# A change to a kernel

A Trainium2 kernel in raw Bass. Each change is traced through the code before it is run; then its result is given, and at the end why.

## The inputs

From the reference program:

~~~python
kernel_name = 'mk_flamingo_gated_d2_seqx_r4_58bd3a'
~~~

The reference program's inputs, by name, type and shape:

~~~text
x: float32 [8, 100, 512]
ctx_2048: float32 [8, 361, 512]
g_xattn: float32 [2]
g_ffn: float32 [2]
L0_xattn_wq: float32 [512, 2048]
L0_xattn_wk: float32 [512, 512]
L0_xattn_wv: float32 [512, 512]
L0_xattn_wo: float32 [2048, 512]
L0_xattn_wk_ctx: float32 [512, 512]
L0_xattn_wv_ctx: float32 [512, 512]
L0_xattn_q_norm_w: float32 [128]
L0_xattn_k_norm_w: float32 [128]
L0_ffn_w_fc: float32 [1280, 512]
L0_ffn_w_proj: float32 [512, 1280]
L1_xattn_Wq: float32 [512, 512]
L1_xattn_bq: float32 [512]
L1_xattn_Wkv: float32 [512, 1024]
L1_xattn_bkv: float32 [1024]
L1_xattn_Wp: float32 [512, 512]
L1_xattn_bp: float32 [512]
L1_ffn_gate_w: float32 [16, 512]
L1_ffn_w1: float32 [16, 512, 352]
L1_ffn_w2: float32 [16, 352, 512]
L1_ffn_sw1: float32 [1, 512, 352]
L1_ffn_sw2: float32 [1, 352, 512]
~~~

## The kernel

This version passes the check below. Parts that the changes do not touch are left out, as marked.

~~~python
from contextlib import ExitStack
import concourse.bass as bass
from concourse import mybir
F32 = mybir.dt.float32
F32R = mybir.dt.float32r
BF16 = mybir.dt.bfloat16
ALU = mybir.AluOpType
ACT = mybir.ActivationFunctionType
AX = mybir.AxisListType.X
NB, T, D = 8, 100, 512
SC = 361
KC = D // 128
# ... lines 13 to 15 left out
HQ, HKV, HD = 16, 4, 128
# ... lines 17 to 28 left out
NE, EH = 16, 352
# ... lines 30 to 36 left out
def layer0_attention(nc, env, x, ctxT, wq, wk, wv, wo, wkc, wvc, qw, kw, cos, sin, gates):
    X, ident, gate = env["X"], env["ident"], env["gate"]
    with ExitStack() as ctx:
        def sb(name, shape, dt=F32):
            return ctx.enter_context(nc.sbuf_tensor("a_" + name, shape, dt))
        def ps(name, shape, dt=F32):
            return ctx.enter_context(nc.psum_tensor("a_" + name, shape, dt))
        def sem(name):
            return ctx.enter_context(nc.semaphore("a_" + name))
        wq_sb = sb("wq", [128, KC, HQ * HD])
        wk_sb, wv_sb = sb("wk", [128, KC, HKV * HD]), sb("wv", [128, KC, HKV * HD])
        wkc_hl, wvc_hl = sb("wkc", [128, 2, KC, HKV * HD], F32R), sb("wvc", [128, 2, KC, HKV * HD], F32R)
# ... lines 49 to 54 stand in the diff
        cos_sb, sin_sb = sb("cos", [T, HD]), sb("sin", [T, HD])
        qw_sb, kw_sb = sb("qw", [T, HD]), sb("kw", [128, HD])
# ... lines 57 to 76 left out
        wkc_raw = v_sb[:]
# ... lines 78 to 80 left out
        pT = [ps(f"pT{i}", [128, 512]) for i in range(2)]
        pR = [ps(f"pR{i}", [128, 512]) for i in range(2)]
        pV, pY = ps("pV", [128, 512]), ps("pY", [128, 512])
        x_in, wkc_in, wq_in, wk_in, wv_in, wvc_in, wo_in, small_in = (
            sem(n) for n in ("x_in", "wkc_in", "wq_in", "wk_in", "wv_in", "wvc_in", "wo_in", "small_in"))
        ctx_in = sem("ctx_in")
        const_ready, mask_ready = sem("const_ready"), sem("mask_ready")
        ctx_hi, ctx_split = sem("ctx_hi"), sem("ctx_split")
        w_hi, w_split = sem("w_hi"), sem("w_split")
        var_ready, std_ready, xn_ready = sem("var_ready"), sem("std_ready"), sem("xn_ready")
        piece_full = sem("piece_full")
# ... lines 92 to 105 left out
        SLOT = {0: XT, 1: 1, 3: 2, 5: 3, 7: 4, 9: 5, 11: 6, 13: 7, 15: 8}
        START = (("q", 0), ("q", 1), ("v", VS), ("q", 2), ("v", V0), ("q", 3), ("v", V0 + 1), ("v", V0 + 2))
# ... lines 108 to 119 stand in the diff
                sp.wait_ge(turn_full, TURNS * b - TURNS + 8)
                sp.dma_start(ctx_raw, ctxT[b]).then_inc(ctx_in, 16)
        @block.gpsimd
        def _(pool):
            make_identity(pool, nc, ident, const_ready)
            nc.gpsimd.memset(mask[:], 0.0)
            nc.gpsimd.memset(identb[:], 0.0)
            pool.drain()
            nc.gpsimd.affine_select(out=mask[:], in_=mask[:], compare_op=ALU.is_ge, fill=NEG, base=0,
                                    pattern=[[-1, T]], channel_multiplier=1)
            nc.gpsimd.affine_select(out=identb[:], in_=identb[:], compare_op=ALU.not_equal, fill=1.0, base=0,
                                    pattern=[[-1, T]], channel_multiplier=1).then_inc(mask_ready, 1)
        @block.tensor
        def _(pe):
            def piece(u, j, first=False):
# ... lines 135 to 141 left out
                if j == XT:
                    pe.wait_ge(xn_ready, u + 1)
                    for c in range(KC):
                        mm = nc.tensor.transpose(out[:, c * T:(c + 1) * T], xn[:, c * 128:(c + 1) * 128],
                                                 ident[0:T, 0:T])
# ... lines 147 to 162 left out
                if j < KS:
                    pe.wait_ge(wq_in, 16)
                    rhs = [wq_sb[:, c, (j - 1) * 512:j * 512] for c in range(KC)]
                else:
                    w_sb, w_in = (wk_sb, wk_in) if j == KS else (wv_sb, wv_in)
# ... lines 168 to 172 left out
            def turns_and_values(b):
                pe.wait_ge(piece_dve, DVEP * b + KS)
                for what, g in START:
# ... lines 176 to 179 left out
                    for r in range(REP):
                        h = REP * g + r
                        mm = nc.tensor.transpose(pT[g % 2][:, r * T:(r + 1) * T], qr[:, h * HD:(h + 1) * HD],
                                                 ident[0:T, 0:T])
                    mm.then_inc(turn_full, 1)
                pe.wait_ge(k_scaled, b + 1)
                for g in range(HKV):
                    pe.wait_ge(turn_free, TURNS * b + 4 + g + 1)
                    for c in range(4):
                        n = ROWS0[c]
                        mm = nc.tensor.transpose(pT[g % 2][:, OFF0[c]:OFF0[c] + n], kr[0:n, c, g * HD:(g + 1) * HD],
                                                 ident[0:n, 0:n])
# ... lines 192 to 201 left out
            def turn_probs(b, h):
                pe.wait_ge(p_ready, HQ * b + h + 1)
                pe.wait_ge(turn_free, TURNS * b + 8 + h + 1)
                for c in range(4):
                    n = ROWS0[c]
                    mm = nc.tensor.transpose(pT[h % 2][0:n, c * T:(c + 1) * T], P[:, h % 3, OFF0[c]:OFF0[c] + n],
                                             ident[0:T, 0:T])
# ... lines 209 to 240 left out
            pe.sem_inc(pv_full, 2)
# ... lines 242 to 248 left out
        @block.scalar
        def _(act):
# ... lines 251 to 257 left out
            def context_hi(u):
                act.wait_ge(ctx_in, 16 * (u + 1))
# ... lines 260 to 263 left out
            def batch(b, more):
                for what, g in START:
                    if what == "v":
                        if g == VS:
                            act.wait_ge(piece_dve, DVEP * b + DVEP)
                            nc.scalar.activation(qsr[:], qss[:], ACT.Sqrt, bias=eps_rms[0:T, :])
                            nc.scalar.activation(ksr[:], kss[:], ACT.Sqrt, bias=eps_rms[:, :]).then_inc(sqrt_done, 1)
# ... lines 271 to 281 left out
                for i in range(HQ + 2):
                    if i < HQ:
                        act.wait_ge(nm_ready, HQ * b + i + 1)
                        nc.scalar.activation(P[:, i % 3, :], pS[i % 2][0:T, 0:KEYS0], ACT.Exp, bias=nm[:, i:i + 1],
# ... lines 286 to 290 left out
                    if i >= 2:
# ... lines 292 to 294 left out
                            act.wait_ge(pv_full, HKV * b + h // REP + 1)
                        nc.scalar.copy(PTs[:, h // REP % 2, :, h % REP * T:(h % REP + 1) * T],
# ... lines 297 to 312 stand in the diff
        @block.vector
        def _(dve):
            def normalise(b):
                nc.vector.tensor_scalar(xn[:], X[0:T, b, :], mv[:, b, 0:1], rstd[:, b, :], ALU.subtract, ALU.mult)\
# ... lines 317 to 324 left out
            def rotate(dst, j, c_ap, s_ap):
# ... lines 326 to 334 left out
                nc.vector.tensor_tensor(dst, t1[:], t2[:], ALU.add).then_inc(piece_dve, 1)
# ... lines 336 to 358 left out
            def batch(b, more):
                dve.wait_ge(sqrt_done, b + 1)
                nc.vector.reciprocal(kscale[:], ksr[:])
                nc.vector.reciprocal(qscale[:], qsr[:])
# ... lines 363 to 375 left out
                for i in range(HQ + 5):
# ... lines 377 to 382 left out
                    if 1 <= i <= HQ:
                        h = i - 1
                        dve.wait_ge(exp_done, 2 + HQ * b + h + 1)
                        nc.vector.reciprocal(rden[:, h:h + 1], den[:, h:h + 1])
# ... lines 387 to 400 left out
                                                  pV[:, 0:REP * T].rearrange("p (r t) -> p r t", r=REP))\
                                .then_inc(av_done, 1)
# ... lines 403 to 408 stand in the diff
            nc.vector.memset(eps_rms[:], HD * EPS_RMS)
# ... lines 410 to 432 stand in the diff
                if j == KS:
                    context_lo(0)
# ... lines 435 to 441 stand in the diff
            batch(NB - 1, False)
def layer0_ffn(nc, env, w_fcT, w_projT):
    X, ident, gate = env["X"], env["ident"], env["gate"]
    N = HALF * T
    with ExitStack() as ctx:
        def sb(name, shape, dt=F32):
            return ctx.enter_context(nc.sbuf_tensor("b_" + name, shape, dt))
        def ps(name, shape, dt=F32):
            return ctx.enter_context(nc.psum_tensor("b_" + name, shape, dt))
        def sem(name):
            return ctx.enter_context(nc.semaphore("b_" + name))
        wf, wp = sb("wf", [128, KC * FH]), sb("wp", [128, FC * D])
        below = sb("below", [128, KC * FH], BF16)
        qf, qp = sb("qf", [128, KC, FH], F32R), sb("qp", [128, FC, D], F32R)
# ... lines 456 to 462 stand in the diff
        relu, hid = sb("relu", [128, 2, N]), sb("hid", [128, 2, N])
        hp = sb("hp", [128, 2, FC, N], F32R)
# ... lines 465 to 471 left out
        var_ready, std_ready, xn_ready, x_full = sem("var_ready"), sem("std_ready"), sem("xn_ready"), sem("x_full")
# ... lines 473 to 475 left out
        o_full, o_done = sem("o_full"), sem("o_done")
        FPARTS, PPARTS = 2, 5
        block = ctx.enter_context(nc.Block())
        @block.sync
        def _(sp):
            for i, (dst, src) in enumerate(((wf, w_fcT), (wp, w_projT))):
                sp.dma_start(dst[:].rearrange("p (c n) -> p c n", n=src.shape[1]),
                             src.rearrange("(c p) n -> p c n", p=128)).then_inc(w_in[i], 16)
        @block.tensor
        def _(pe):
            for b in range(NB):
                pe.wait_ge(xn_ready, b + 1)
                if b >= 2:
                    pe.wait_ge(xlo_ready, b - 1)
                for c in range(KC):
                    mm = nc.tensor.transpose(pX[b % 2][:, c * T:(c + 1) * T], xn[:, b % 2, c * 128:(c + 1) * 128],
                                             ident[0:T, 0:T])
                mm.then_inc(x_full, 1)
            pe.wait_ge(ones_ready, 1)
            def total(i):
                pe.wait_ge(abs_done, i + 1)
                nc.tensor.matmul(pM[i][:, 0:1], ones[:], rowsum[:, i:i + 1], start=True, stop=True).then_inc(sum_full, 1)
            total(0)
            pe.wait_ge(xlo_ready, NB)
            for f in range(2):
                for m in range(FC):
                    at = FC * f + m
                    pe.wait_ge(q_ready, FPARTS if m >= FC // FPARTS else 1)
                    if at >= 2:
                        pe.wait_ge(relu_ready, at - 1)
                    for k, (p, c) in enumerate((p, c) for p in range(2) for c in range(KC)):
                        mm = nc.tensor.matmul(pH[m % 2][:, 0:N], qf[:, c, m * 128:(m + 1) * 128],
                                              xp[:, p, c, f * N:(f + 1) * N], start=(k == 0), stop=(k == 2 * KC - 1))
                    mm.then_inc(h_full, 1)
                    if at == 1:
                        total(1)
                pe.wait_ge(q_ready, FPARTS + PPARTS)
                pe.wait_ge(lo_ready, FC * (f + 1))
                for j in range(HALF):
                    if HALF * f + j >= 2:
                        pe.wait_ge(o_done, HALF * f + j - 1)
                    for k, (m, p) in enumerate((m, p) for m in range(FC) for p in range(2)):
                        mm = nc.tensor.matmul(pO[j % 2][0:T, :], hp[:, p, m, j * T:(j + 1) * T], qp[:, m, :],
                                              start=(k == 0), stop=(k == 2 * FC - 1))
                    mm.then_inc(o_full, 1)
        @block.scalar
        def _(act):
            act.wait_ge(var_ready, 1)
            nc.scalar.activation(std[:], mv[:, :, 1:2], ACT.Sqrt, bias=eps[:]).then_inc(std_ready, 1)
            for b in range(NB):
                act.wait_ge(x_full, b + 1)
                nc.scalar.copy(xp[:, 0, :, b * T:(b + 1) * T], pX[b % 2][:, 0:KC * T].rearrange("p (c t) -> p c t", c=KC))\
                    .then_inc(xhi_ready, 1)
            for i, w in enumerate((wf, wp)):
                act.wait_ge(w_in[i], 16)
                if i:
                    act.drain()
                nc.scalar.activation(absw[:], w[:], ACT.Abs, accum_out=rowsum[:, i:i + 1]).then_inc(abs_done, 1)
            for f in range(2):
                for m in range(FC + 1):
                    at = FC * f + m
                    if m < FC:
                        act.wait_ge(h_full, at + 1)
                        nc.scalar.activation(relu[:, m % 2, :], pH[m % 2][:, 0:N], ACT.Relu).then_inc(relu_ready, 1)
                    if m >= 1:
                        if at >= 3:
                            act.wait_ge(lo_ready, at - 2)
                        nc.scalar.activation(hid[:, (m - 1) % 2, :], relu[:, (m - 1) % 2, :], ACT.Square)
                        nc.scalar.activation(hp[:, 0, m - 1, :], relu[:, (m - 1) % 2, :], ACT.Square).then_inc(hi_ready, 1)
                    act.drain()
        @block.vector
# ... lines 547 to 557 stand in the diff
            dve.drain()
            def normalise(b):
                if b >= 2:
                    dve.wait_ge(x_full, b - 1)
                nc.vector.tensor_scalar(xn[:, b % 2, :], X[0:T, b, :], mv[:, b, 0:1], rstd[:, b, :],
# ... lines 563 to 590 left out
            for f in range(2):
# ... lines 592 to 604 left out
                if f == 0:
# ... lines 606 to 609 left out
                    nc.vector.tensor_tensor(scale[:], scale[:], gate[:, 2:3], ALU.mult)
                    dve.drain()
                for j in range(HALF):
                    dve.wait_ge(o_full, HALF * f + j + 1)
                    nc.vector.scalar_tensor_tensor(X[0:T, HALF * f + j, :], pO[j % 2][0:T, :], scale[0:T, :],
                                                   X[0:T, HALF * f + j, :], ALU.mult, ALU.add).then_inc(o_done, 1)
def fake_quant_steps(nc, dve, absmax, step, inv, group_scale=1.0):
    nc.vector.tensor_scalar(step, absmax, group_scale / 127.0, 1e-8, ALU.mult, ALU.max)
    dve.drain()
    nc.vector.reciprocal(inv, step)
# ... lines 620 to 623 left out
def layer1_context(nc, env, ctxT, Wkv, bkv):
    X, mv, rstd = env["X"], env["mv"], env["rstd"]
    K3T, V, vstep = env["K3T"], env["V"], env["vstep"]
    NCH = NB * NC
    with ExitStack() as ctx:
        def sb(name, shape, dt=F32):
            return ctx.enter_context(nc.sbuf_tensor("c_" + name, shape, dt))
        def ps(name, shape, dt=F32):
            return ctx.enter_context(nc.psum_tensor("c_" + name, shape, dt))
        def sem(name):
            return ctx.enter_context(nc.semaphore("c_" + name))
        scratch = env["scratch"]
# ... lines 636 to 639 left out
        bias = sb("bias", [128, 2 * D])
# ... lines 641 to 645 left out
        stats, std, eps = sb("stats", [T, 6]), sb("std", [T, NB, 1]), sb("eps", [T, 1])
        identb = env["identb"]
# ... lines 648 to 651 left out
        ctx_in = [sem("ctx_in0"), sem("ctx_in1")]
# ... lines 653 to 660 left out
        var_ready, std_ready = sem("var_ready"), sem("std_ready")
        block = ctx.enter_context(nc.Block())
# ... lines 663 to 673 left out
        @block.sync
        def _(sp):
            sp.dma_start(ctx_sb[0], ctxT[0]).then_inc(ctx_in[0], 16)
            sp.dma_start(wkv, Wkv.rearrange("(c p) n -> p c n", p=128)).then_inc(w_in, 16)
            sp.dma_start(ctx_sb[1], ctxT[1]).then_inc(ctx_in[1], 16)
            sp.dma_start(bias[:], bkv.partition_broadcast(128)).then_inc(bias_in, 16)
            with sp.Fori(1, NB // 2) as w:
                for i in range(2):
                    sp.wait_ge(kv_full, BODY * w - BODY + NC * (i + 1))
                    sp.dma_start(ctx_sb[i], ctxT[2 * w + i]).then_inc(ctx_in[i], 16)
        @block.gpsimd
        def _(pool):
            nc.gpsimd.memset(identb[:], 0.0)
            pool.drain()
            nc.gpsimd.affine_select(out=identb[:], in_=identb[:], compare_op=ALU.not_equal, fill=1.0, base=0,
                                    pattern=[[-1, 128]], channel_multiplier=1).then_inc(ident_ready, 1)
            pool.wait_ge(vmax_ready, 1)
            nc.gpsimd.partition_all_reduce(vall[:], vmax[:], 128, bass.bass_isa.ReduceOp.max).then_inc(vall_ready, 1)
        @block.tensor
        def _(pe):
            def turn(w, k):
                n = CROWS[k % NC]
                pe.wait_ge(lo_ready, 1 + BODY * w + k + 1)
                pe.wait_ge(copied, 2 * (BODY * w + k) + 2)
                for j in range(2):
                    out = pT[k % 2][j][:].bitcast(BF16)
                    for r in range(8):
                        mm = nc.tensor.transpose(out[0:96, r * 128:r * 128 + n], k3[0:n, k % 2, 8 * j + r, :],
                                                 identb[0:n, 0:n])
                mm.then_inc(turned, 1)
            pe.sem_inc(turned, 2)
            pe.wait_ge(w_in, 16)
            pe.wait_ge(ident_ready, 1)
            def step(w, k):
                if k < BODY:
                    i, c = k // NC, k % NC
                    n = CROWS[c]
                    if c == 0:
                        pe.wait_ge(ctx_in[i], 16 * (w + 1))
                    pe.wait_ge(kv_read, BODY * w + k + 1)
                    for half, out in ((0, pK[k % 2]), (1, pV[k % 2])):
                        for d in range(KC):
                            mm = nc.tensor.matmul(out[0:n, :], ctx_sb[i][:, d, COFF[c]:COFF[c] + n],
                                                  wkv[:, d, half * D:(half + 1) * D], start=(d == 0), stop=(d == KC - 1))
                    mm.then_inc(kv_full, 1)
                if exists(w, k - 2):
                    turn(w, k - 2)
            chunks(pe, step, 2)
        @block.scalar
        def _(act):
            act.sem_inc(copied, 4)
            act.wait_ge(var_ready, 1)
            nc.scalar.activation(std[:], mv[:, :, 1:2], ACT.Sqrt, bias=eps[:]).then_inc(std_ready, 1)
            def step(w, k):
                if exists(w, k - 2):
                    q = k - 2
                    n = CROWS[q % NC]
                    act.wait_ge(turned, 2 + BODY * w + q + 1)
                    at = 2 * SC * w + SC * (q // NC) + COFF[q % NC]
                    for j in range(2):
                        nc.scalar.copy(K3T[:, 8 * j:8 * j + 8, bass.ds(at, n)],
                                       pT[q % 2][j][:].bitcast(BF16).rearrange("p (r t) -> p r t", t=128)[0:96, :, 0:n])\
                            .then_inc(copied, 1)
                if k < BODY:
                    n = CROWS[k % NC]
                    act.wait_ge(kq_ready, BODY * w + k + 1)
                    act.wait_ge(turned, BODY * w + k + 1)
                    nc.scalar.copy(k3[0:n, k % 2, :, 0:D1], kq[0:n, :].rearrange("p (h d) -> p h d", d=D1))\
                        .then_inc(hi_ready, 1)
                    act.wait_ge(kv_read, 2 + BODY * w + k + 1)
                    act.wait_ge(lo_ready, BODY * w + k + 1)
                    nc.scalar.activation(absv[0:n, :], Vf[0:n, 2 * NC * w + k, :], ACT.Abs).then_inc(abs_ready, 1)
                    act.wait_ge(rest_ready, BODY * w + k + 1)
                    nc.scalar.copy(k3[0:n, k % 2, :, D1:2 * D1], rest[0:n, :].rearrange("p (h d) -> p h d", d=D1))\
                        .then_inc(mid_ready, 1)
            chunks(act, step, 2)
        @block.vector
        def _(dve):
            dve.sem_inc(kv_read, 2)
            dve.sem_inc(lo_ready, 1)
            nc.vector.memset(eps[:], EPS_LN)
# ... lines 755 to 757 left out
            for b in range(NB):
                nc.vector.bn_stats(stats[:], X[0:T, b, :])
                dve.drain()
                nc.vector.bn_aggr(mv[:, b, :], stats[:])
                dve.drain()
            dve.sem_inc(var_ready, 1)
            dve.wait_ge(std_ready, 1)
            nc.vector.reciprocal(rstd[:], std[:])
            def step(w, k):
                q = k - 1
                m = CROWS[q % NC]
                if k < BODY:
                    n = CROWS[k % NC]
                    dve.wait_ge(kv_full, BODY * w + k + 1)
                    nc.vector.tensor_tensor(kb[0:n, :], pK[k % 2][0:n, :], bias[0:n, 0:D], ALU.add)
# ... lines 773 to 776 left out
                if k < BODY:
# ... lines 778 to 786 left out
                    nc.vector.tensor_tensor(Vf[0:n, 2 * NC * w + k, :], pV[k % 2][0:n, :], bias[0:n, D:2 * D], ALU.add)\
# ... lines 788 to 799 left out
            dve.sem_inc(vmax_ready, 1)
# ... lines 801 to 804 left out
            with dve.Fori(0, NB) as b:
                at = NC * b
                v = Vf[:, bass.ds(at, 2), :]
                w = Vf[0:last, bass.ds(at + 2, 1), :]
# ... lines 809 to 811 left out
                nc.vector.tensor_scalar(V[:, bass.ds(at, 2), :], v, MAGIC, -MAGIC, ALU.add, ALU.add)
                nc.vector.tensor_scalar(V[0:last, bass.ds(at + 2, 1), :], w, MAGIC, -MAGIC, ALU.add, ALU.add)
                dve.drain()
def layer1_attention(nc, env, Wq, bq, Wp, bp):
    X, gate, ident, identb, mv, rstd = (env[k] for k in ("X", "gate", "ident", "identb", "mv", "rstd"))
    K3T, V, vstep = env["K3T"], env["V"], env["vstep"]
# ... lines 818 to 825 left out
    with ExitStack() as ctx:
        def sb(name, shape, dt=F32):
            return ctx.enter_context(nc.sbuf_tensor("d_" + name, shape, dt))
        def ps(name, shape, dt=F32):
            return ctx.enter_context(nc.psum_tensor("d_" + name, shape, dt))
        def sem(name):
            return ctx.enter_context(nc.semaphore("d_" + name))
        wq, wp = sb("wq", [128, KC, D]), sb("wp", [128, KC, D])
# ... lines 834 to 837 left out
        qnew, qstep, nqstep = sb("qnew", [T, H1]), sb("qstep", [T, H1]), sb("nqstep", [T, H1])
        q3 = sb("q3", [T, H1, 3, D1], BF16)
# ... lines 840 to 846 stand in the diff
        IT = sb("IT", [128, 2, NCH, T], BF16)
        O, On, OT, y = sb("O", [T, D]), sb("On", [T, D]), sb("OT", [128, KC, T]), sb("y", [T, D])
# ... lines 849 to 859 left out
        o_done, O_ready = sem("o_done"), sem("O_ready")
        OT_ready = sem("OT_s")
        block = ctx.enter_context(nc.Block())
# ... lines 863 to 891 left out
        @block.sync
        def _(sp):
            sp.dma_start(wq[:], Wq.rearrange("(c p) n -> p c n", p=128)).then_inc(w_in, 16)
            sp.dma_start(bq_sb[:], bq.partition_broadcast(T)).then_inc(bias_in, 16)
            sp.dma_start(bp_sb[:], bp.partition_broadcast(T)).then_inc(bias_in, 16)
            sp.dma_start(wp[:], Wp.rearrange("(c p) n -> p c n", p=128)).then_inc(w_in, 16)
        @block.tensor
        def _(pe):
# ... lines 900 to 903 left out
            def turn_x(at, base, t):
                bank = take(at, base, "x")
                pe.wait_ge(xn_ready, t + 1)
                for c in range(KC):
                    mm = nc.tensor.transpose(pT[bank][:, c * T:(c + 1) * T], xn[:, c * 128:(c + 1) * 128], ident[0:T, 0:T])
                mm.then_inc(t_full[bank], 1)
            def project(at, base, name, part, lhs, w):
                a, b = COLS[part]
# ... lines 912 to 915 left out
            def project_q(at, base, t, part):
                if part == 0:
                    pe.wait_ge(xnT_ready, t + 1)
                project(at, base, f"q{part}", part, xnT, wq)
# ... lines 920 to 928 left out
            def turn_O(at, base, t, name="o"):
                pe.wait_ge(O_ready, t + 1)
                bank = take(at, base, name)
                for c in range(KC):
                    mm = nc.tensor.transpose(pT[bank][:, c * T:(c + 1) * T], On[:, c * 128:(c + 1) * 128], ident[0:T, 0:T])
                mm.then_inc(t_full[bank], 1)
            def project_O(at, base, t, part, name="y"):
                if part == 0:
                    pe.wait_ge(OT_ready, t + 1)
                project(at, base, f"{name}{part}", part, OT, wp)
# ... lines 939 to 978 left out
            def tile(t, first, more):
# ... lines 980 to 990 left out
                if not more:
                    turn_O(at, base, t, "last_o")
                    for part in range(3):
                        project_O(at, base, t, part, "last_y")
# ... lines 995 to 997 left out
            for part in range(3):
                project_q(at, 0, 0, part)
# ... lines 1000 to 1008 left out
        @block.scalar
        def _(act):
            def copy_x(at, base, t):
# ... lines 1012 to 1014 left out
                act.sem_inc(xnT_ready, 1)
            def copy_q(at, base, t, j):
# ... lines 1017 to 1021 left out
                act.sem_inc(q_ready, 1)
            def copy_O(at, base, name="o"):
# ... lines 1024 to 1026 left out
                act.sem_inc(OT_ready, 1)
            def exps(t, h, between=None):
                act.wait_ge(nm_ready, H1 * t + h + 1)
                act.wait_ge(rounded, H1 * t + h + 1)
                for s, (key, keys) in enumerate(PIECE):
                    nc.scalar.activation(E[:, h % 2, key:key + keys], pS[s][0:T, 0:keys], ACT.Exp,
                                         bias=nm[:, h % 2, 0:1], scale=nm[:, h % 2, 1:2],
# ... lines 1034 to 1046 left out
            def tile(t, first, more):
# ... lines 1048 to 1063 left out
                act.sem_inc(o_done, 1)
                if not more:
                    copy_O(at, base, "last_o")
            for s in range(PARTS):
                act.sem_inc(e_done[s], 1)
            for i in range(2):
                act.sem_inc(t_free[i], 1)
# ... lines 1071 to 1080 left out
        @block.vector
        def _(dve):
            heads = lambda t_: t_[:].rearrange("p (h d) -> p h d", d=D1)
            def normalise(t):
                nc.vector.tensor_scalar(xn[:], X[0:T, t, :], mv[:, t, 0:1], rstd[:, t, :], ALU.subtract, ALU.mult)\
                    .then_inc(xn_ready, 1)
            def take_q(at, base, part):
                a, b = COLS[part]
                bank = full(dve, at, base, f"q{part}")
# ... lines 1090 to 1104 left out
            def maxima(t, h):
                first = PARTS * (h % 2)
                for s, (_, keys) in enumerate(PIECE):
# ... lines 1108 to 1110 left out
                nc.vector.tensor_reduce(top[:], mx[:, first:first + PARTS], AX, ALU.max)
                nc.vector.tensor_copy(nm[:, h % 2, 1:2], qstep[:, h:h + 1])
                dve.drain()
                nc.vector.tensor_scalar(nm[:, h % 2, 0:1], top[:], nqstep[:, h:h + 1], LN255, ALU.mult, ALU.add)\
                    .then_inc(nm_ready, 1)
            def rounds(t, h):
                dve.wait_ge(e_done[PARTS - 1], 1 + H1 * t + h + 1)
                nc.vector.tensor_scalar(I[:, h % 2, 0:KEYS1], E[:, h % 2, :], MAGIC, -MAGIC, ALU.add, ALU.add)\
                    .then_inc(rounded, 1)
            def finish(t):
                nc.vector.tensor_reduce(rden[:], dsum[:], AX, ALU.add)
                dve.drain()
                nc.vector.reciprocal(rden[:], rden[:])
                dve.wait_ge(o_done, t + 1)
# ... lines 1125 to 1128 left out
            def add_O(at, base, t, part, name="y"):
                a, b = COLS[part]
                bank = full(dve, at, base, f"{name}{part}")
# ... lines 1132 to 1137 stand in the diff
                    if i == H1:
                        nc.vector.tensor_copy(dsum[:, 0:H1 - 1, :], den[:, 0:H1 - 1, :])
# ... lines 1140 to 1162 left out
                if not more:
                    dve.drain()
                    finish(t)
                    for part in range(3):
                        add_O(at, base, t, part, "last_y")
                dve.drain()
            dve.sem_inc(rounded, 2)
# ... lines 1170 to 1175 left out
            for part in range(3):
                take_q(at, 0, part)
# ... lines 1178 to 1182 left out
            rounds(0, 0)
            tile(0, True, True)
# ... lines 1185 to 1191 stand in the diff
    with ExitStack() as ctx:
        def sb(name, shape, dt=F32):
            return ctx.enter_context(nc.sbuf_tensor("e_" + name, shape, dt))
        def ps(name, shape, dt=F32):
            return ctx.enter_context(nc.psum_tensor("e_" + name, shape, dt))
        def sem(name):
            return ctx.enter_context(nc.semaphore("e_" + name))
        NW = 2
        w1_sb = [sb(f"w1{i}", [128, KC, EH]) for i in range(NW)]
        w2_sb = [sb(f"w2{i}", [128, len(EROWS), D]) for i in range(NW)]
        gw = sb("gw", [128, KC, NE])
        xn = sb("xn", [T, 2, D])
        w1_hl = [sb(f"w1_hl{i}", [128, 2, KC, EH], F32R) for i in range(NW)]
        w2_hl = [sb(f"w2_hl{i}", [128, 2, len(EROWS), D], F32R) for i in range(NW)]
        xT = sb("xT", [128, KC, NB * T])
# ... lines 1207 to 1213 stand in the diff
        gscore = sb("gscore", [T, NB, GR])
        grank, gcmp = sb("grank", [T, NB, GR]), sb("gcmp", [T, NB, GR])
        rank, cmp = sb("rank", [T, NB, NE]), sb("cmp", [T, NB, NE])
        total = sb("total", [T, NB, 1])
        weight = sb("weight", [T, NB, NE + 1])
# ... lines 1219 to 1223 left out
        var_ready, std_ready = sem("var_ready"), sem("std_ready")
# ... lines 1225 to 1230 left out
        w1_hi, w2_hi = sem("w1_hi"), sem("w2_hi")
        w1_split, w2_split = sem("w1_split"), sem("w2_split")
# ... lines 1233 to 1238 stand in the diff
        def number(e, i):
            return e if isinstance(e, int) else NW * e + i
        @block.sync
        def _(sp):
            def load(e, i):
                sp.dma_start(w1_sb[i][:], w1[e]).then_inc(w_in[i], 16)
                sp.dma_start(w2_sb[i][:, 0:2, :], w2[e, 0:256, :].rearrange("(c p) n -> p c n", p=128)).then_inc(w_in[i], 16)
                sp.dma_start(w2_sb[i][0:EROWS[2], 2, :], w2[e, 256:EH, :]).then_inc(w_in[i], 16)
            sp.dma_start(gw[:], gate_wT.rearrange("(c p) n -> p c n", p=128)).then_inc(gw_in, 16)
            for i in range(NW):
                load(i, i)
            with sp.Fori(1, NE // NW) as w:
                for i in range(NW):
                    sp.wait_ge(w_used[i], w)
# ... lines 1253 to 1258 stand in the diff
            for b in range(NB):
                pe.wait_ge(xn_ready, b + 1)
                if b >= 2:
                    pe.wait_ge(xT_ready, b - 1)
                for c in range(KC):
                    mm = nc.tensor.transpose(pX[b % 2][:, c * T:(c + 1) * T], xn[:, b % 2, c * 128:(c + 1) * 128],
                                             ident[0:T, 0:T])
# ... lines 1266 to 1268 left out
            for b in range(NB):
                for c in range(KC):
                    mm = nc.tensor.matmul(pX[0][0:T, b * NE:(b + 1) * NE], xT[:, c, b * T:(b + 1) * T], gw[:, c, :],
# ... lines 1272 to 1284 left out
            def output_half(e, i, half):
# ... lines 1286 to 1288 left out
                for j in range(HALF):
                    k = HALF * half + j
                    pe.wait_ge(o_done, OPER * number(e, i) + k + 1)
# ... lines 1292 to 1302 left out
            with pe.Fori(0, NE // NW) as w:
                for i in range(NW):
                    expert(w, i)
            expert(NE, 0)
        @block.scalar
        def _(act):
            act.sem_inc(h_ready, 3)
            act.wait_ge(var_ready, 1)
            nc.scalar.activation(std[:], mv[:, :, 1:2], ACT.Sqrt, bias=eps[:]).then_inc(std_ready, 1)
# ... lines 1312 to 1323 left out
            nc.scalar.activation(score[:], pX[0][0:T, 0:NB * NE].rearrange("p (b e) -> p b e", e=NE), ACT.Sigmoid)\
                .then_inc(score_ready, 1)
            def expert(e, i, after=None):
                at = number(e, i)
                for half in range(2):
                    for m in range(NM):
                        act.wait_ge(h_full, HPER * at + NM * half + m + 1)
                        act.wait_ge(h_split, HPER * at + NM * half + m + 1)
                        if m == 0:
                            act.wait_ge(o_full, OPER * at + HALF * half + HALF)
# ... lines 1334 to 1339 left out
            with act.Fori(0, NE // NW) as w:
                for i in range(NW):
                    expert(w, i, (w + i, 1 - i))
            expert(NE, 0)
        @block.vector
        def _(dve):
# ... lines 1346 to 1356 stand in the diff
            dve.drain()
            for b in range(NB):
                if b >= 2:
                    dve.wait_ge(x_full, b - 1)
                nc.vector.tensor_scalar(xn[:, b % 2, :], X[0:T, b, :], mv[:, b, 0:1], rstd[:, b, :],
# ... lines 1362 to 1370 left out
            def split_w2(at, i):
# ... lines 1372 to 1377 left out
                dve.sem_inc(w_used[i], 1)
# ... lines 1379 to 1401 left out
            rank_of(rank, cmp, score, NE)
# ... lines 1403 to 1406 left out
            op(nc.vector.reciprocal(total[:], total[:]))
            op(nc.vector.memset(weight[:], 1.0))
            op(nc.vector.tensor_tensor(weight[:, :, 0:NE], score[:], total[:].to_broadcast([T, NB, NE]), ALU.mult))
            op(nc.vector.tensor_scalar(weight[:], weight[:], gate[0:T, 3:4], None, ALU.mult))
            dve.sem_inc(o_done, 4)
            dve.sem_inc(h_split, 6)
            def expert(e, i, more=True):
# ... lines 1414 to 1422 left out
                for k in range(NB):
                    if more and k == HALF:
                        split_w2(at + 1, 1 - i)
                    dve.wait_ge(o_full, OPER + OPER * at + k + 1)
                    nc.vector.scalar_tensor_tensor(X[0:T, k, :], pO[k % 4][0:T, :], weight[:, k, bass.ds(at, 1)],
                                                   X[0:T, k, :], ALU.mult, ALU.add).then_inc(o_done, 1)
                dve.drain()
            with dve.Fori(0, NE // NW) as w:
# ... lines 1431 to 1442 stand in the diff
        layer0_ffn(nc, env, dram["w_fcT"], dram["w_projT"])
        with ExitStack() as inner:
            def sb(name, shape, dt=F32):
                env[name] = inner.enter_context(nc.sbuf_tensor(name, shape, dt))
            sb("mv", [T, NB, 2])
            sb("rstd", [T, NB, 1])
            sb("identb", [128, 128], BF16)
            sb("vstep", [128, D])
            sb("K3T", [96, H1, KEYS1], BF16)
            sb("scratch", [128, KC * (1024 + 2 * SC)])
# ... lines 1453 to 1469 stand in the diff
    f = np.outer(np.arange(T, dtype=np.float32), inv).astype(np.float32)
    cos, sin = np.cos(f).astype(np.float32), np.sin(f).astype(np.float32)
    return np.concatenate([cos, cos], 1), np.concatenate([-sin, sin], 1)
def kernel(**inputs):
# ... lines 1474 to 1479 left out
    data = {
# ... lines 1481 to 1484 left out
        "wq": a["L0_xattn_wq"], "wk": a["L0_xattn_wk"], "wv": a["L0_xattn_wv"], "wo": a["L0_xattn_wo"],
# ... lines 1486 to 1490 left out
        "gate_wT": a["L1_ffn_gate_w"].T,
        "w1": _np.concatenate([a["L1_ffn_w1"], a["L1_ffn_sw1"]]).reshape(NE + 1, KC, 128, EH).transpose(0, 2, 1, 3),
        "w2": _np.concatenate([a["L1_ffn_w2"], a["L1_ffn_sw2"]]),
# ... lines 1494 to 1496 left out
    arrays, dram = {}, {}
    for name, v in data.items():
        v = _np.ascontiguousarray(v)
        arrays["in_" + name] = v
        dram[name] = nc.dram_tensor("in_" + name, v.shape, _mybir.dt.from_np(v.dtype), kind="ExternalInput").ap()
    out = nc.dram_tensor("out_0", (NB, T, D), F32, kind="ExternalOutput").ap()
    build(nc, dram, out)
    r = _run(nc, [arrays], core_ids=[0])
    return r.results[0]["out_0"]
~~~

## The check

Each version is built for the chip and then run in the instruction-level simulator with its race detector on. The run must end, and the outputs must be finite and agree with the reference within bounds. A version can fail by a data race, a semaphore race, a deadlock, NaN or inf, wrong values, a read of memory that it has not written, or a refusal by the build. The simulator fills memory that was never written with NaN and refuses most reads of bytes that still belong to an earlier tile.

## Change 1, to the kernel above

~~~diff
--- before.py
+++ after.py
@@ -49,6 +49,7 @@
         wo_sb = sb("wo", [128, HQ, D])
         ctx_hl = sb("ctx", [128, 2, KC, SC], F32R)
         xn, xnT = sb("xn", [T, D]), sb("xnT", [128, KC, T])
+        mv_one = sb("mv_one", [T, 1, 2])
         stats, mv = sb("stats", [T, 6]), sb("mv", [T, NB, 2])
         std, rstd = sb("std", [T, NB, 1]), sb("rstd", [T, NB, 1])
         eps_ln, eps_rms = sb("eps_ln", [128, 1]), sb("eps_rms", [128, 1])
@@ -108,12 +109,14 @@
         block = ctx.enter_context(nc.Block())
         @block.sync
         def _(sp):
-            sp.dma_start(X[0:T], x.rearrange("b p d -> p b d")).then_inc(x_in, 16)
+            sp.dma_start(X[0:T, 0, :], x[0]).then_inc(x_in, 16)
             sp.dma_start(ctx_raw, ctxT[0]).then_inc(ctx_in, 16)
             for dst, src in ((cos_sb, cos), (sin_sb, sin), (qw_sb, qw.partition_broadcast(T)),
                              (kw_sb, kw.partition_broadcast(128)), (g_sb, gates.partition_broadcast(128))):
                 sp.dma_start(dst[:], src).then_inc(small_in, 16)
-            for dst, src, done in ((wq_sb[:], wq, wq_in), (wk_sb[:], wk, wk_in), (wkc_raw, wkc, wkc_in),
+            sp.dma_start(wq_sb[:], wq.rearrange("(c p) n -> p c n", p=128)).then_inc(wq_in, 16)
+            sp.dma_start(X[0:T, 1:NB, :], x[1:NB].rearrange("b p d -> p b d")).then_inc(x_in, 16)
+            for dst, src, done in ((wk_sb[:], wk, wk_in), (wkc_raw, wkc, wkc_in),
                                    (wv_sb[:], wv, wv_in), (wvc_raw, wvc, wvc_in), (wo_sb[:], wo, wo_in)):
                 sp.dma_start(dst, src.rearrange("(c p) n -> p c n", p=128)).then_inc(done, 16)
             with sp.Fori(1, NB) as b:
@@ -297,16 +300,18 @@
                                        pT[h % 2][:, 0:4 * T].rearrange("p (c t) -> p c t", c=4)).then_inc(turn_free, 1)
             act.sem_inc(turn_free, 2)
             act.sem_inc(exp_done, 2)
+            act.wait_ge(var_ready, 1)
+            nc.scalar.activation(std[:, 0:1], mv[:, 0:1, 1:2], ACT.Sqrt, bias=eps_ln[0:T, :]).then_inc(std_ready, 1)
             act.wait_ge(gate_ready, 1)
             nc.scalar.activation(gate[:], g_sb[:], ACT.Tanh)
-            act.wait_ge(var_ready, 1)
-            nc.scalar.activation(std[:], mv[:, :, 1:2], ACT.Sqrt, bias=eps_ln[0:T, :]).then_inc(std_ready, 1)
             context_hi(0)
             for j in range(Q0, VS):
                 if j == K0:
                     weights_hi(wkc_hl, wkc_raw, wkc_in)
                 squares(0, j, first=True)
             weights_hi(wvc_hl, wvc_raw, wvc_in)
+            act.wait_ge(var_ready, 2)
+            nc.scalar.activation(std[:, 1:NB], mv[:, 1:NB, 1:2], ACT.Sqrt, bias=eps_ln[0:T, :]).then_inc(std_ready, 1)
             with act.Fori(0, NB - 1) as b:
                 batch(b, True)
             batch(NB - 1, False)
@@ -403,6 +408,13 @@
                 dve.wait_ge(y_full, b + 1)
                 nc.vector.scalar_tensor_tensor(X[0:T, b, :], pY[0:T, :], gate[0:T, 0:1], X[0:T, b, :],
                                                ALU.mult, ALU.add).then_inc(y_done, 1)
+                dve.drain()
+                nc.vector.bn_stats(stats[:], X[0:T, b, :])
+                dve.drain()
+                nc.vector.bn_aggr(mv_one[:, 0, :], stats[:])
+                dve.drain()
+                nc.vector.tensor_copy(env["mv_next"][:, bass.ds(b, 1), :], mv_one[:])
+                dve.drain()
             dve.sem_inc(av_done, 1)
             dve.sem_inc(y_done, 1)
             nc.vector.memset(eps_ln[:], EPS_LN)
@@ -410,23 +422,24 @@
             nc.vector.memset(kss[:], 1.0)
             nc.vector.memset(pT[0][:], 0.0)
             nc.vector.memset(pT[1][:], 0.0)
+            dve.drain()
+            def statistics(b):
+                nc.vector.bn_stats(stats[:], X[0:T, b, :])
+                dve.drain()
+                nc.vector.bn_aggr(mv[:, b, :], stats[:])
+                dve.drain()
+            dve.wait_ge(x_in, 16)
+            statistics(0)
+            dve.sem_inc(var_ready, 1)
             dve.wait_ge(small_in, 80)
-            dve.drain()
             dve.sem_inc(gate_ready, 1)
             hf = HD // 2
             for w, c_ap, s_ap in ((qw_sb, qcos, qsin), (kw_sb, kcos, ksin)):
                 nc.vector.tensor_tensor(c_ap[:], cos_sb[:], w[0:T, :], ALU.mult)
                 nc.vector.tensor_tensor(s_ap[:, 0:hf], sin_sb[:, 0:hf], w[0:T, hf:HD], ALU.mult)
                 nc.vector.tensor_tensor(s_ap[:, hf:HD], sin_sb[:, hf:HD], w[0:T, 0:hf], ALU.mult)
-            dve.wait_ge(x_in, 16)
-            for b in range(NB):
-                nc.vector.bn_stats(stats[:], X[0:T, b, :])
-                dve.drain()
-                nc.vector.bn_aggr(mv[:, b, :], stats[:])
-                dve.drain()
-            dve.sem_inc(var_ready, 1)
             dve.wait_ge(std_ready, 1)
-            nc.vector.reciprocal(rstd[:], std[:])
+            nc.vector.reciprocal(rstd[:, 0:1], std[:, 0:1])
             dve.drain()
             normalise(0)
             for j in range(VS):
@@ -435,7 +448,14 @@
                 if j == K0:
                     weights_lo(wkc_hl, wkc_raw, 1)
                 piece(0, j)
+                if 1 <= j < NB:
+                    if j == 1:
+                        dve.wait_ge(x_in, 32)
+                    statistics(j)
+            dve.sem_inc(var_ready, 1)
             weights_lo(wvc_hl, wvc_raw, 2)
+            dve.wait_ge(std_ready, 2)
+            nc.vector.reciprocal(rstd[:, 1:NB], std[:, 1:NB])
             dve.drain()
             with dve.Fori(0, NB - 1) as b:
                 batch(b, True)
@@ -456,7 +476,7 @@
         absw = sb("absw", [128, KC * FH])
         rowsum, ones = sb("rowsum", [128, 2]), sb("ones", [128, 128])
         mean, thr, nthr, scale = sb("mean", [128, 2]), sb("thr", [128, 2]), sb("nthr", [128, 2]), sb("scale", [128, 1])
-        stats, mv, eps = sb("stats", [T, 6]), sb("mv", [T, NB, 2]), sb("eps", [T, 1])
+        mv, eps = env["mv_next"], sb("eps", [T, 1])
         std, rstd = sb("std", [T, NB, 1]), sb("rstd", [T, NB, 1])
         xn = sb("xn", [T, 2, D])
         xp = sb("xp", [128, 2, KC, NB * T], F32R)
@@ -547,11 +567,7 @@
         def _(dve):
             nc.vector.memset(ones[:], 1.0).then_inc(ones_ready, 1)
             nc.vector.memset(eps[:], EPS_LN)
-            for b in range(NB):
-                nc.vector.bn_stats(stats[:], X[0:T, b, :])
-                dve.drain()
-                nc.vector.bn_aggr(mv[:, b, :], stats[:])
-                dve.drain()
+            dve.drain()
             dve.sem_inc(var_ready, 1)
             dve.wait_ge(std_ready, 1)
             nc.vector.reciprocal(rstd[:], std[:])
@@ -840,7 +856,8 @@
         Q3T = sb("Q3T", [96, H1, T], BF16)
         mx, nm, den, rden = sb("mx", [T, 2 * PARTS]), sb("nm", [T, 2, 2]), sb("den", [T, H1, PARTS]), sb("rden", [T, H1, 1])
         dsum = sb("dsum", [T, H1, PARTS])
-        top = sb("top", [T, 1])
+        mv_one = sb("mv_one", [T, 1, 2])
+        top, stats = sb("top", [T, 1]), sb("stats", [T, 6])
         E = sb("E", [T, 2, KEYS1])
         PAD = 128 - CROWS[-1]
         I = sb("I", [T, 2, KEYS1 + PAD], BF16)
@@ -1132,6 +1149,14 @@
                 nc.vector.tensor_tensor(y[:, a:b], pT[bank][0:T, 0:b - a], bp_sb[:, a:b], ALU.add).then_inc(t_free[bank], 1)
                 dve.drain()
                 nc.vector.scalar_tensor_tensor(X[0:T, t, a:b], y[:, a:b], gate[0:T, 1:2], X[0:T, t, a:b], ALU.mult, ALU.add)
+                if part == 2:
+                    dve.drain()
+                    nc.vector.bn_stats(stats[:], X[0:T, t, :])
+                    dve.drain()
+                    nc.vector.bn_aggr(mv_one[:, 0, :], stats[:])
+                    dve.drain()
+                    nc.vector.tensor_copy(env["mv_next"][:, bass.ds(t, 1), :], mv_one[:])
+                    dve.drain()
             def tile(t, first, more):
                 at, base = uses(t, first, more)
                 for i in range(LAG, H1 + LAG):
@@ -1185,7 +1210,7 @@
             with dve.Fori(1, NB - 1) as t:
                 tile(t, False, True)
             tile(NB - 1, False, False)
-def layer1_moe(nc, env, gate_wT, w1, w2):
+def layer1_moe(nc, env, gate_wT, w1, w2, out):
     X, gate, ident = env["X"], env["gate"], env["ident"]
     N = HALF * T
     GR, GS = 4, 4
@@ -1207,7 +1232,7 @@
         xT_hl = sb("xT_hl", [128, 2, KC, NB * T], F32R)
         hT = sb("hT", [128, 2, len(EROWS), N])
         hT_hl = sb("hT_hl", [128, 2, 2, len(EROWS), N], F32R)
-        stats, mv, eps = sb("stats", [T, 6]), sb("mv", [T, NB, 2]), sb("eps", [T, 1])
+        mv, eps = env["mv_next"], sb("eps", [T, 1])
         std, rstd = sb("std", [T, NB, 1]), sb("rstd", [T, NB, 1])
         score = sb("score", [T, NB, NE])
         pair = sb("pair", [T, NB * GR, 6])
@@ -1233,6 +1258,7 @@
         o_full = sem("o_full")
         o_done = sem("o_done")
         w_used = [sem(f"w_used{i}") for i in range(NW)]
+        stored = sem("stored")
         block = ctx.enter_context(nc.Block())
         NM = len(EROWS)
         HPER, OPER = 2 * NM, NB
@@ -1253,6 +1279,10 @@
                     load(NW * w + i, i)
             sp.wait_ge(w_used[0], NE // NW)
             load(NE, 0)
+            for k in range(NB):
+                sp.wait_ge(o_done, 4 + OPER * NE + k + 1)
+                sp.dma_start(out[k], X[0:T, k, :]).then_inc(stored, 16)
+            sp.wait_ge(stored, 16 * NB)
         @block.tensor
         def _(pe):
             pe.sem_inc(o_full, OPER)
@@ -1346,11 +1376,7 @@
             def op(ins):
                 dve.drain()
             nc.vector.memset(eps[:], EPS_LN)
-            for b in range(NB):
-                nc.vector.bn_stats(stats[:], X[0:T, b, :])
-                dve.drain()
-                nc.vector.bn_aggr(mv[:, b, :], stats[:])
-                dve.drain()
+            dve.drain()
             dve.sem_inc(var_ready, 1)
             dve.wait_ge(std_ready, 1)
             nc.vector.reciprocal(rstd[:], std[:])
@@ -1431,12 +1457,13 @@
                 for i in range(NW):
                     expert(w, i)
             expert(NE, 0, more=False)
-def build(nc, dram, out, stop="E"):
+def build(nc, dram, out):
     with ExitStack() as ctx:
         X = ctx.enter_context(nc.sbuf_tensor("X", [128, NB, D], F32))
         ident = ctx.enter_context(nc.sbuf_tensor("ident", [128, 128], F32))
         gate = ctx.enter_context(nc.sbuf_tensor("gate", [128, 4], F32))
-        env = {"X": X, "ident": ident, "gate": gate}
+        mv_next = ctx.enter_context(nc.sbuf_tensor("mv_next", [T, NB, 2], F32))
+        env = {"X": X, "ident": ident, "gate": gate, "mv_next": mv_next}
         layer0_attention(nc, env, dram["x"], dram["ctxT"], dram["wq"], dram["wk"], dram["wv"], dram["wo"],
                          dram["wk_ctx"], dram["wv_ctx"], dram["q_norm_w"], dram["k_norm_w"], dram["cos"], dram["sin"],
                          dram["gates"])
@@ -1453,17 +1480,7 @@
             env["V"] = env["scratch"][:, 0:NB * NC * D // 2].bitcast(BF16).rearrange("p (c n) -> p c n", n=D)
             layer1_context(nc, env, dram["ctxT"], dram["Wkv"], dram["bkv"])
             layer1_attention(nc, env, dram["Wq"], dram["bq"], dram["Wp"], dram["bp"])
-        layer1_moe(nc, env, dram["gate_wT"], dram["w1"], dram["w2"])
-        store_out(nc, env, out)
-def store_out(nc, env, out):
-    X = env["X"]
-    with ExitStack() as ctx:
-        stored = ctx.enter_context(nc.semaphore("stored"))
-        block = ctx.enter_context(nc.Block())
-        @block.sync
-        def _(sp):
-            sp.dma_start(out.rearrange("b p d -> p b d"), X[0:T]).then_inc(stored, 16)
-            sp.wait_ge(stored, 16)
+        layer1_moe(nc, env, dram["gate_wT"], dram["w1"], dram["w2"], out)
 def rope_tables():
     import numpy as np
     inv = (1.0 / np.float32(10000.0) ** (np.arange(0, HD, 2, dtype=np.float32) / np.float32(HD))).astype(np.float32)
~~~

### Trace

**Step 1. The diff, hunk by hunk.**
- Attention buffers: new `mv_one` [T,1,2].
- Sync loads: `x` becomes two DMAs, `x[0]` and `x[1:NB]`, both adding 16 to `x_in`. `wq` leaves the loop and sits between them.
- Scalar: the square root is split over `std[:, 0:1]` and `std[:, 1:NB]`, with `var_ready` 1 and 2 and `std_ready` 1 and 2.
- Vector batch tail: statistics of the updated `X[0:T, b, :]` go to `mv_next`.
- Vector prologue: `statistics(0)` after `x_in` 16, the others inside the piece loop after `x_in` 32; `rstd` is filled in two parts.
- layer0_ffn: `mv` becomes `env["mv_next"]`; the statistics loop goes.
- layer1_attention: new `mv_one` and `stats`; statistics in `add_O` at part 2.
- layer1_moe: `mv` becomes `mv_next`, the statistics loop goes, and eight stores from `X` use a new `stored`.
- build: `mv_next` is added and `store_out` removed.

**Step 2. Shapes and legality.** `std[:, 0:1]` is [100,1,1] and `mv[:, 0:1, 1:2]` is [100,1,1]. The other pair is [100,7,1] on both sides. `env["mv_next"][:, bass.ds(b, 1), :]` is [100,1,2], like `mv_one[:]`. All are fp32 in SBUF, starting at partition 0. The separate `wq` DMA keeps the loop's rearrangement. New space is at most 8 + 64 bytes per partition in the first phase and 8 + 24 + 64 in layer 1 attention, before padding; growth is small and the full sum cannot be formed from the printed lines.

**Step 3. Does the square-root handshake close, or do the engines wait in a ring?** Vector drains its memsets, waits `x_in`, runs `statistics(0)` (whose last line is a drain) and increments `var_ready` to 1. Scalar waits for 1, reads `eps_ln` and `mv[:, 0]`, and raises `std_ready` to 1. Vector then needs `small_in` 80 and raises `gate_ready`, which Scalar awaits next. No ring forms here.

For the second half, Scalar waits for `var_ready` 2 only after all `squares` and both `weights_hi` calls. Vector raises it after the piece loop and before `weights_lo(wvc_hl, wvc_raw, 2)`, whose partner `weights_hi(wvc_hl, ...)` already precedes Scalar's wait. Vector's `std_ready` 2 follows both. The printed order is acyclic.

**Step 4. Are all eight statistics made before use?** The condition `1 <= j < NB` asks for j = 1 to 7, so `range(VS)` must reach 7. The definition of VS is left out. `SLOT` carries pieces 0 to 8, and `START` separates the four value pieces VS, V0, V0+1, V0+2, which agrees with VS = 9. Trips j = 1, 4 and 7 then fill `mv[:, 1]`, `mv[:, 4]` and `mv[:, 7]`; j = 8 adds none. The final `reciprocal(rstd[:, 1:NB], ...)` is followed by a drain before `batch(0, True)`.

**Step 5. Does moving `gate_ready` expose the memsets?** The drain that followed `wait_ge(small_in, 80)` now stands before `statistics`, still after the memsets of `eps_ln`, `kss` and `pT`. Nothing that Scalar gets from `gate_ready` is written between that drain and the increment, except statistics with their own drains. `g_sb` comes from a DMA covered by the 80, the total of five increments of 16. That edge holds.

**Step 6. Can `dve.wait_ge(x_in, 16)` be met by the wrong increments?** The sync queue issues `sp.dma_start(X[0:T, 0, :], x[0]).then_inc(x_in, 16)`, then the context, five small loads and `wq`, then `sp.dma_start(X[0:T, 1:NB, :], ...).then_inc(x_in, 16)`. No wait stands between the two x loads.

The Trainium skill's DMA page says that each participating engine contributes a +1 as its share lands, that the hardware path adds the remainder of 16 at once, and that two in-flight DMAs sharing a semaphore can satisfy a wait before the first has landed. It also says that completion is not FIFO per issuing engine.

Numbers: with 100 partitions outermost on both sides, k = 10. The first load adds 6 immediately and ten single increments later. The second likewise adds 6 immediately when issued. If the first has landed on four engines, the count is 6 + 4 = 10; issuing the second makes it 16 with six engines of `x[0]` outstanding. The wait passes and `bn_stats(stats[:], X[0:T, 0, :])` may read rows not yet written.

**Step 7. Does some other line order the two loads?** The intervening DMAs have no sync-side wait. Vector's `wait_ge(small_in, 80)` comes after `statistics(0)` and does not hold the sync queue. `wait_ge(x_in, 32)` protects only j = 1 to 7, since 32 is the full total. The distance of seven DMAs makes the overlap unlikely in timing, but it is no ordering edge. In the old code a single x load made 16 a full count. The wait is therefore satisfiable by increments of two different DMAs.

**Step 8. Statistics carried to later phases.** In attention, `X` is updated, drained, reduced to `stats`, drained, aggregated, drained, copied and drained, so the next trip may reuse `stats` and `mv_one`. FFN reads all eight slices: trips 0 to 6 of the loop plus `batch(NB - 1, False)`. Its `eps` memset is drained before `var_ready`.

In `add_O`, the drain at part 2 covers the three column parts if part 2 is last, which the printed final calls show; the calls inside the steady loop are left out. Layer 1 context still makes its own `mv`.

**Step 9. Output stores.** `o_done` starts at 4. Sixteen experts add 8 each, giving 132. Shared expert trip k = 0 raises it to 133, and k = 7 to 140. The sync waits are 4 + 128 + k + 1, exactly 133 to 140, and each increment is attached to the write of `X[0:T, k, :]`. Eight stores raise `stored` to 128, awaited as a total, so mixing is harmless there. The old `store_out` waited only for its own store.

**Step 10. Weighing.** The handshakes, shapes and store counts close. The open place is `wait_ge(x_in, 16)`: two unordered loads feed one semaphore and the wait needs only one load's worth. The resulting stale read of `X` would be a consequence, while the ambiguous wait is present on every schedule and is met first. The forecast is a semaphore race at `x_in`; the main doubt is whether the check treats two loads on one queue as finishing in order.

Verdict before the run: it fails with a semaphore race (chance of passing: 33 in 100).

### Result

The version failed with a semaphore race.

~~~text
SemaphoreRace: SP (I-60) increments semaphore 100:a_x_in from 16 to 32 and is not ordered after DVE (I-1457)'s wait for it >= 16, which can be met by SP (I-52) (incremented it to 16) and also by this update: on hardware the wait may pass after either.
~~~

## Trying a fix

Steps 6 and 7 found this fault: I-52 is the `x[0]` load, I-60 the `x[1:NB]` load taking `a_x_in` from 16 to 32, and I-1457 Vector's wait for 16. A separate semaphore for the second load makes each 16 a full total; `stored` is awaited only in full.

~~~diff
--- before.py
+++ after.py
@@ -86,4 +86,5 @@
             sem(n) for n in ("x_in", "wkc_in", "wq_in", "wk_in", "wv_in", "wvc_in", "wo_in", "small_in"))
         ctx_in = sem("ctx_in")
+        x_rest = sem("x_rest")
         const_ready, mask_ready = sem("const_ready"), sem("mask_ready")
         ctx_hi, ctx_split = sem("ctx_hi"), sem("ctx_split")
@@ -116,5 +117,5 @@
                 sp.dma_start(dst[:], src).then_inc(small_in, 16)
             sp.dma_start(wq_sb[:], wq.rearrange("(c p) n -> p c n", p=128)).then_inc(wq_in, 16)
-            sp.dma_start(X[0:T, 1:NB, :], x[1:NB].rearrange("b p d -> p b d")).then_inc(x_in, 16)
+            sp.dma_start(X[0:T, 1:NB, :], x[1:NB].rearrange("b p d -> p b d")).then_inc(x_rest, 16)
             for dst, src, done in ((wk_sb[:], wk, wk_in), (wkc_raw, wkc, wkc_in),
                                    (wv_sb[:], wv, wv_in), (wvc_raw, wvc, wvc_in), (wo_sb[:], wo, wo_in)):
@@ -451,5 +452,5 @@
                 if 1 <= j < NB:
                     if j == 1:
-                        dve.wait_ge(x_in, 32)
+                        dve.wait_ge(x_rest, 16)
                     statistics(j)
             dve.sem_inc(var_ready, 1)
~~~

`x_in` and `x_rest` each receive one load's 16, so neither wait can be met by another DMA, and statistics for trips 1 to 7 still wait for the second load. The cost is one more semaphore and no SBUF. The run stopped early, so a race in the carried statistics or the final stores may still be hidden; steps 8 and 9 hold for the printed lines, which makes a pass likely. Chance of passing: 88 in 100.

The patched version passed the check.

The pass confirms that the message went once `x_in` and `x_rest` each count one DMA; the patched version was not run on a chip. This cures the fault rather than quieting the check: Vector's first wait can be filled by the `x[0]` load alone. It adds no order between the loads and gives up no overlap, only one semaphore. The three edits were tested together. The printed waits on `stored` and `small_in` ask for full totals and need no mending.

## Why change 1 failed

The rule is the check's: an increment that a wait for at least a count did not count, and that could meet the wait in place of one it did count, must be ordered after the wait, or after the increments it did count. Two DMAs issued from the sync queue, as here, with no wait between them give neither order. The chip's side is on the Trainium skill's DMA page, as step 6 retells it. On a chip `bn_stats` could read rows of `X[0:T, 0, :]` not yet written; this was not run, and the seven DMAs between probably make it rare. Before the change a single x load fed `x_in`.

The trace in hindsight. The forecast was right and for the right cause. Steps 6 and 7 decided it, and both hold. Recounted: five small loads make 80; seven DMAs stand between the x loads; with k = 10, 6 + 4 + 6 = 16 leaves six engines of the first load outstanding; the `o_done` waits run from 133 to 140. Step 4's VS = 9 is inferred, its definition being left out, and step 8 notes unseen calls. The result settles the doubt in step 10 for this wait: the check does not take the increments of these two loads on one queue as ordered. The patched version's pass agrees with the closed handshakes and store counts of steps 3 and 9.

To carry over. When one load is split into several DMAs that keep the old semaphore, check every wait below the new total. Where a later DMA's increment is ordered neither after that wait nor after the increments it counts, give the parts separate semaphores, wait for the full total, or add the missing order.
